# A change to a kernel

A Trainium2 kernel in raw Bass. Each change is traced through the code before it is run; then its result is given, and at the end why.

## The inputs

From the reference program:

~~~python
kernel_name = 'mk_xattn_seq_d4_seqx_r8_8b941d'
~~~

The reference program's inputs, by name, type and shape:

~~~text
x: float32 [8, 256, 256]
ctx_1024: float32 [8, 1601, 128]
pos_1xS: int32 [1, 256]
mask_BxS_ik0: int32 [8, 256]
mask_BxS2_bk0: bool [8, 1601]
L0_xattn_ln_in_w: float32 [256]
L0_xattn_ln_post_attn_w: float32 [256]
L0_xattn_ln_post_cross_w: float32 [256]
L0_xattn_v_qkv: float32 [256, 768]
L0_xattn_l_qkv: float32 [256, 768]
L0_xattn_v_dense: float32 [256, 256]
L0_xattn_l_dense: float32 [256, 256]
L0_xattn_cq_w: float32 [256, 128]
L0_xattn_ckv_w: float32 [128, 256]
L0_xattn_cdense_w: float32 [128, 256]
L0_xattn_v_gate: float32 [256, 688]
L0_xattn_v_up: float32 [256, 688]
L0_xattn_v_down: float32 [688, 256]
L0_xattn_l_gate: float32 [256, 688]
L0_xattn_l_up: float32 [256, 688]
L0_xattn_l_down: float32 [688, 256]
L1_xattn_ln_q_g: float32 [256]
L1_xattn_ln_q_b: float32 [256]
L1_xattn_Wq: float32 [256, 1024]
L1_xattn_Wkv: float32 [128, 2048]
L1_xattn_Wo: float32 [1024, 256]
L1_xattn_attn_gate: float32 [1]
L1_xattn_ln_ff_g: float32 [256]
L1_xattn_ln_ff_b: float32 [256]
L1_xattn_W1: float32 [256, 1024]
L1_xattn_W2: float32 [1024, 256]
L1_xattn_ff_gate: float32 [1]
L2_xattn_W_mem: float32 [256, 128]
L2_xattn_W_gate: float32 [256, 512]
L2_xattn_b_gate: float32 [256]
L2_xattn_norm_w: float32 [256]
L3_xattn_W_mem: float32 [256, 128]
L3_xattn_W_gate: float32 [256, 512]
L3_xattn_b_gate: float32 [256]
L3_xattn_norm_w: float32 [256]
~~~

## The kernel

This version passes the check below. Parts that the changes do not touch are left out, as marked.

~~~python
import numpy as np
import concourse.bass as bass
from concourse import mybir
from contextlib import ExitStack
F32, F32R, BF16 = mybir.dt.float32, mybir.dt.float32r, mybir.dt.bfloat16
I32, U8 = mybir.dt.int32, mybir.dt.uint8
ACT, ALU, AX = mybir.ActivationFunctionType, mybir.AluOpType, mybir.AxisListType
P = 128
B, S, D = 8, 256, 256
DC = D // P
C = 128
NK = 1601
KT = -(-NK // P)
KLAST = NK - (KT - 1) * P
NKP = NK + NK % 2
MW = -(-NKP // 4)
NC = 4
KCH = [(i * (NKP // 8 * 2), NKP // 8 * 2 if i < NC - 1 else NKP - i * (NKP // 8 * 2)) for i in range(NC)]
# ... lines 19 to 21 left out
NG = NH // 4
NP = NH // 2
# ... lines 24 to 42 left out
    def banks(self, name, n, width=512):
# ... lines 44 to 167 left out
    def values(self, sp, b):
        sp.dma_start(self.v[:, b % 2], self.v_d[b]).then_inc(self.v_loaded[b % 2], 16)
# ... lines 170 to 189 left out
        var_ready, ln_ready, rs_ready = ph.sem("var_ready"), ph.sem("ln_ready"), ph.sem("rs_ready")
# ... lines 191 to 193 left out
        v_ready, v_copied, v_set, out_free = (ph.sem(n) for n in ("v_ready", "v_copied", "v_set", "out_free"))
# ... lines 195 to 320 left out
PRIME = 4
# ... lines 322 to 324 left out
def counted(eng, sem, n):
    if isinstance(n, int) and n <= 0:
        return
    eng.wait_ge(sem, n + PRIME)
# ... lines 329 to 349 left out
def following(u, per):
    b, p, g, n = u
    if g + 1 < per:
        return b, p, g + 1, n + 1
    return None if isinstance(b, int) and b == B - 1 else (b + 1, 1 - p, 0, n + 1)
def self_attention(nc, c, ph, early, ahead_, out_d):
    with ph:
# ... lines 357 to 365 left out
        max_ready, maxed, negmax_ready, diag_ready = (ph.sem(n) for n in ("max_ready", "maxed", "negmax_ready", "diag_ready"))
        s0_ready, s1_ready, p0_ready, p1_ready = (ph.sem(n) for n in ("s0_ready", "s1_ready", "p0_ready", "p1_ready"))
        av_ready, av_copied, sum_ready, ln_ready, rsum_ready, out_ready = (
            ph.sem(n) for n in ("av_ready", "av_copied", "sum_ready", "ln_ready", "rsum_ready", "out_ready"))
        ROWS = (slice(0, 64), slice(64, P))
        def two_banks(ps, width):
            return ps[:].rearrange("p (i x) -> p i x", i=2)[:, :, 0:width]
        with nc.Block() as block:
# ... lines 374 to 408 left out
                def step(u, nxt):
                    b, p, g, n = u
                    pool.wait_ge(rsum_ready, n + 1 + PRIME)
                    pool.wait_ge(stored[g], b * 64 + PRIME)
                    nc.gpsimd.tensor_tensor(out[:, g], av[:, g % 2], rsum[:], ALU.mult).then_inc(out_ready, 1)
# ... lines 414 to 441 left out
            def _(dve):
# ... lines 443 to 461 left out
                def step(u, nxt):
                    if nxt and following(nxt, NG):
                        maxima(following(nxt, NG))
                each_unit(NG, ahead, step)
            @block.tensor
            def _(pe):
# ... lines 468 to 484 left out
                def scores(u, t):
                    b, p, g, n = u
                    lo, w = t * P, S - t * P
# ... lines 488 to 503 left out
                def values(u, t):
# ... lines 505 to 529 left out
                def step(u, nxt):
# ... lines 531 to 628 left out
def first_layer_output(nc, c, ph, early, ahead, x1_d, q_d):
    with ph:
# ... lines 631 to 637 left out
        ae0_ready, ae_ready, at_ready, x1_ready, sq_ready, var_ready, ln_ready, rs_ready, xn_ready = (
# ... lines 639 to 779 left out
def width(t):
    return P if t < KT - 1 else KLAST
class Cross0Early:
# ... lines 783 to 803 left out
    def context_chunk(self, nc, pool, c, b, p, i):
        keys, w = slice(KCH[i][0], KCH[i][0] + KCH[i][1]), KCH[i][1]
# ... lines 806 to 824 left out
def cross_attention_0(nc, src, c, ph, early, ahead_, out_d):
    with ph:
# ... lines 827 to 829 left out
        k_high = ph.sb("k_high", [P, 2, 2, 512], F32R)
        ks = ph.sb("ks", [P, NG, NKP], F32R)
        partmax, negmax = ph.sb("partmax", [P, 2, 2, 2, NC]), ph.sb("negmax", [P, 2, 4])
# ... lines 833 to 836 left out
        m_ps, s_ps, av_ps = ph.banks("m", 2, 1024), ph.banks("s", 3), ph.banks("av", 1)[0]
        stored, ln_ready = ph.sems2("stored"), ph.sem("ln_ready")
        kp_ready, k_high_ready, k_ready, vp_ready, cv_ready = (
            ph.sem(n) for n in ("kp_ready", "k_high_ready", "k_ready", "vp_ready", "cv_ready"))
        max_ready, maxed, negmax_ready, diag_ready, shift_ready, shifted = (
            ph.sem(n) for n in ("max_ready", "maxed", "negmax_ready", "diag_ready", "shift_ready", "shifted"))
        s_ready, probs_ready, probs_used, av_copied, sum_ready, rsum_ready, out_ready = (
            ph.sem(n) for n in ("s_ready", "probs_ready", "probs_used", "av_copied", "sum_ready", "rsum_ready", "out_ready"))
        NM = 4 * NC
        ROWS = (slice(0, 64), slice(64, P))
# ... lines 847 to 851 left out
        K_SET, K_SET_AHEAD, V_SET, SHIFT_SET, SUM_SET = (1, 1), (0, 1), (0, 1), 1, 1
        k_at, v_at, shift_at = {2: (0, 0), 3: (0, 1), 5: (1, 0), 6: (1, 1)}, 4, 11
        def tile(u, nxt, step):
            if step >= KT:
                u, step = nxt, step - KT
# ... lines 857 to 862 left out
        with nc.Block() as block:
            @block.sync
            def _(sp):
# ... lines 866 to 874 left out
                def step(u, nxt):
# ... lines 876 to 895 left out
            def _(pool):
                prime(pool, diag_ready, out_ready)
                def diagonals(u):
# ... lines 899 to 914 left out
                def step(u, nxt):
                    b, p, g, n = u
                    if nxt:
                        diagonals(nxt)
                    pool.wait_ge(rsum_ready, n + 1 + PRIME)
                    pool.wait_ge(stored[g % 2], (b * 2 + g // 2) * 64 + PRIME)
                    nc.gpsimd.tensor_tensor(out[:, g % 2], av[:], rsum[:], ALU.mult).then_inc(out_ready, 1)
                    if g == 0 and not (isinstance(b, int) and b == B - 1):
                        context_parts(b + 1, 1 - p)
                units(pool, NG, diagonals, step)
            @block.scalar
            def _(act):
# ... lines 927 to 936 left out
                def values(u, i):
# ... lines 938 to 964 left out
                def inverse_sum(u):
                    b, p, g, n = u
                    act.wait_ge(ln_ready, n + 1 + PRIME)
                    act.wait_ge(out_ready, n + PRIME)
                    nc.scalar.activation(rsum[:], ln_sum[:], ACT.Exp, scale=-1.0).then_inc(rsum_ready, 1)
# ... lines 970 to 1007 left out
                def step(u, nxt):
                    for t in range(2, KT + 1):
                        beside(u, nxt, t)
                    if nxt:
                        beside(nxt, following(nxt, NG), 1, u)
                    else:
                        log_sum(u)
                        inverse_sum(u)
                units(act, NG, ahead, step)
            @block.vector
            def _(dve):
                prime(dve, k_ready, maxed, negmax_ready, shifted, av_copied)
                def k_half(u, i, h, sets=K_SET):
                    b, p, g, n = u
                    k0, w = KCH[2 * i + h]
# ... lines 1023 to 1025 left out
                def maxima(u, q, sets=M_SET):
                    b, p, g, n = u
                    (jt, i), w = divmod(q, NC), KCH[q % NC][1]
                    if q == 0:
                        dve.wait_ge(negmax_ready, n * 2 - 1 + PRIME)
                    dve.wait_ge(max_ready, n * NM + q + 1 + PRIME)
                    if q == 8:
                        dve.wait_ge(negmax_ready, n * 2 + PRIME)
                    nc.vector.tensor_reduce(partmax[:, :, jt // 2, jt % 2, i:i + 1], m_pair(sets[q], w), AX.X, ALU.max
                                            ).then_inc(maxed, 1)
                def negative_maxima(u, j):
                    b, p, g, n = u
                    dve.wait_ge(maxed, n * NM + 8 * j + 8 + PRIME)
# ... lines 1039 to 1041 left out
                def add_shift(u):
                    b, p, g, n = u
                    dve.wait_ge(shift_ready, n + 1 + PRIME)
                    nc.vector.tensor_tensor(qd[:, g].rearrange("p j s -> p (j s)"), m_ps[SHIFT_SET][:, 0:2 * S],
                                            qd[:, g].rearrange("p j s -> p (j s)"), ALU.add).then_inc(shifted, 1)
                def copy_av(u):
                    b, p, g, n = u
                    dve.wait_ge(probs_used, (n + 1) * KT + PRIME)
                    dve.wait_ge(out_ready, n + PRIME)
                    nc.vector.tensor_copy(av[:], av_ps[:, 0:S]).then_inc(av_copied, 1)
# ... lines 1052 to 1071 left out
                def ahead(u):
                    second = following(u, NG)
# ... lines 1074 to 1088 left out
                def step(u, nxt):
                    for t in range(1, KT + 1):
                        beside(u, nxt, t)
                units(dve, NG, ahead, step)
            @block.tensor
            def _(pe):
                prime(pe, kp_ready, vp_ready, max_ready, shift_ready, s_ready, probs_used, sum_ready)
                pe.wait_ge(w_ready, 32)
                def k_chunk(u, i, h, sets=K_SET):
                    b, p, g, n = u
                    k0, w = KCH[2 * i + h]
                    if i == 0 and h == 0:
                        pe.wait_ge(wl_ready, 1)
                        pe.wait_ge(cl_ready, (b + 1) * NC + PRIME)
                    o, cols, keys = m_ps[sets[i]][:, h * 512:h * 512 + w], slice(g * P, (g + 1) * P), slice(k0, k0 + w)
                    nc.tensor.matmul(o, wk_hi[:, cols], c_hi[:, p, keys], start=True, stop=False)
                    nc.tensor.matmul(o, wk_hi[:, cols], c_lo[:, p, keys], start=False, stop=False)
                    nc.tensor.matmul(o, wk_lo[:, cols], c_hi[:, p, keys], start=False, stop=True).then_inc(kp_ready, 1)
# ... lines 1107 to 1113 left out
                def maxima(u, q, sets=M_SET):
# ... lines 1115 to 1117 left out
                    if q == 0:
                        pe.wait_ge(k_ready, (n + 1) * 4 + PRIME)
# ... lines 1120 to 1131 left out
                def scores(of_tile):
                    (b, p, g, n), t = of_tile
                    w = width(t)
                    if t == 0:
                        pe.wait_ge(shifted, n + 1 + PRIME)
                    for r in range(2):
                        k = g * KT * 2 + 2 * t + r
                        pe.wait_ge(probs_ready, b * NG * KT * 2 + (k - 2 if k > 2 else (-1, 0, 0)[k]) + PRIME)
                        nc.tensor.matmul(s_ps[bank(of_tile, r)][0:w], ks[ROWS[r], g, t * P:t * P + w], qd[ROWS[r], g],
                                         start=True, stop=True).then_inc(s_ready, 1)
                def values(of_tile):
                    (b, p, g, n), t = of_tile
                    w = width(t)
                    pe.wait_ge(probs_ready, (n * KT + t + 1) * 2 + PRIME)
# ... lines 1146 to 1152 left out
                def max_item(nxt, after, q):
                    n = nxt[3]
                    if q == 11 and nxt[2] == 0:
                        pe.wait_ge(cv_ready, nxt[0] * 2 + 1 + PRIME)
                    elif q == 15 and after:
                        pe.wait_ge(k_ready, after[3] * 4 + 4 + PRIME)
                    elif q == 15:
                        pe.wait_ge(ln_ready, n - 1 + PRIME)
                    else:
                        pe.wait_ge(maxed, n * NM + FREED[q] + PRIME)
                    maxima(nxt, q)
                def max_after_item(nxt, after, q):
                    if q < 2:
                        pe.wait_ge(maxed, nxt[3] * NM + 15 + q + PRIME)
                    elif q == 4:
                        pe.wait_ge(shifted, nxt[3] + 1 + PRIME)
                    else:
                        pe.wait_ge(maxed, after[3] * NM + FREED[q] + PRIME)
                    maxima(after, q)
                def key_item(nxt, after, i, h):
                    if i == 0 and h == 0:
                        pe.wait_ge(ln_ready, nxt[3] - 1 + PRIME)
                    elif i == 1 and nxt[2] == 0 and h == 0:
                        pe.wait_ge(cv_ready, nxt[0] * 2 + 2 + PRIME)
                    elif i == 1 and nxt[2]:
                        pe.wait_ge(k_ready, after[3] * 4 + h + 1 + PRIME)
                    k_chunk(after, i, h)
# ... lines 1180 to 1187 left out
                def ahead(u):
                    second = following(u, NG)
# ... lines 1190 to 1194 left out
                    for q in range(NM):
                        if q > 1:
                            pe.wait_ge(maxed, q - 1 + PRIME)
                        maxima(u, q, M_SET_AHEAD)
                    for i in range(2):
                        pe.wait_ge(maxed, NM - 1 + i + PRIME)
# ... lines 1201 to 1207 left out
                    for q in range(1, 7):
                        if q == 1:
                            pe.wait_ge(shifted, 1 + PRIME)
                        else:
                            pe.wait_ge(maxed, NM + q - 1 + PRIME)
# ... lines 1213 to 1215 left out
                def step(u, nxt):
                    b, p, g, n = u
                    after = nxt and following(nxt, NG)
                    for t in range(1, KT + 1):
                        now = tile(u, nxt, t)
                        soon = tile(u, nxt, t + 1)
                        items = max_at.get(t, ()) if nxt else ()
                        later = max_after_at.get(t, ()) if after else ()
                        first = 1 if t < 11 else 0
                        if soon:
                            scores(soon)
                        for q in items[:1]:
                            max_item(nxt, after, q)
                        if nxt and t == shift_at:
                            pe.wait_ge(maxed, (after[3] * NM + 2 if after else nxt[3] * NM + 16) + PRIME)
                            shift(nxt)
                        if after and t in k_at:
                            key_item(nxt, after, *k_at[t])
                        for q in later[:first]:
                            max_after_item(nxt, after, q)
                        if now:
                            values(now)
                        for q in items[1:]:
                            max_item(nxt, after, q)
                        if nxt and nxt[2] == 0 and t == v_at:
                            pe.wait_ge(maxed, nxt[3] * NM + 11 + PRIME)
                            values_made(nxt, 0)
                            pe.wait_ge(k_ready, after[3] * 4 + 2 + PRIME)
# ... lines 1244 to 1247 left out
                    if after:
                        pe.wait_ge(maxed, after[3] * NM + 5 + PRIME)
                    elif nxt:
                        pe.wait_ge(shifted, nxt[3] + 1 + PRIME)
                    else:
                        pe.wait_ge(ln_ready, n + PRIME)
# ... lines 1254 to 1257 left out
                units(pe, NG, ahead, step)
def v_share(g):
    lo = (0, 4, 7, 10, 13)
    return range(lo[g % 4], lo[g % 4 + 1])
# ... lines 1262 to 1270 left out
def cross_attention_1(nc, c, ph, early, ahead_, masked_d, out_d):
    with ph:
# ... lines 1273 to 1275 left out
        k_hi, k_lo = ph.sb("k_hi", [P, 2, NKP], F32R), ph.sb("k_lo", [P, 2, NKP], F32R)
        q_hi, q_lo, shf = (ph.sb(n, [P, 2, S], F32R) for n in ("q_hi", "q_lo", "shf"))
        v = ph.sb("v", [P, 2, KT, 512])
        partmax, negmax = ph.sb("partmax", [P, 4, NC]), ph.sb("negmax", [P, 4])
# ... lines 1280 to 1285 left out
        s_ps, r_ps, av_ps = ph.banks("s", 2, 1024), ph.banks("r", 3), ph.banks("av", 1)[0]
        loaded, stored, chunk_loaded = ph.sems2("loaded"), ph.sems2("stored"), [ph.sem(f"chunk_loaded{i}") for i in range(NC - 1)]
        ln_ready, bias_ready = ph.sem("ln_ready"), ph.sem("bias_ready")
        w_hi_ready, w_lo_ready = ph.sem("w_hi_ready"), ph.sem("w_lo_ready")
        kp_ready, kh_ready, k_ready, vp_ready, v_ready, qh_ready, q_ready = (
            ph.sem(n) for n in ("kp_ready", "kh_ready", "k_ready", "vp_ready", "v_ready", "qh_ready", "q_ready"))
        max_ready, maxed, negmax_ready, diag_ready, shift_ready, shifted = (
            ph.sem(n) for n in ("max_ready", "maxed", "negmax_ready", "diag_ready", "shift_ready", "shifted"))
        s_ready, probs_ready, probs_used, added, av_copied, sum_ready, rsum_ready, out_ready = (
            ph.sem(n) for n in ("s_ready", "probs_ready", "probs_used", "added", "av_copied", "sum_ready", "rsum_ready", "out_ready"))
# ... lines 1296 to 1307 stand in the diff
            b, p, g, n = u
# ... lines 1309 to 1317 stand in the diff
                return None
            return (half_batch[0] * 2 + half_batch[2]) * KT + share[j] + 1
        with nc.Block() as block:
            @block.sync
            def _(sp):
                prime(sp, *stored)
                def load(b, p):
                    counted(sp, probs_used, (b - 1) * NP * KT + EARLY - PRIME)
# ... lines 1326 to 1331 left out
                def ahead(u):
                    for i, (k0, width_) in enumerate(KCH):
                        keys = slice(k0, k0 + width_)
                        for part, dst in enumerate((c_hi, c_lo)):
                            sp.dma_start(dst[:, 0, keys].bitcast(F32), masked_d[0, :, part, keys]
                                         ).then_inc(chunk_loaded[i] if i < NC - 1 else loaded[0], 16)
                def step(u, nxt):
                    b, p, g, n = u
                    after = nxt and following(nxt, NP)
# ... lines 1341 to 1351 left out
                units(sp, NP, ahead, step)
# ... lines 1353 to 1355 left out
            def _(pool):
                prime(pool, added, added, q_ready, out_ready)
                def queries_low(u):
                    b, p, g, n = u
                    pool.wait_ge(qh_ready, n + 1 + PRIME)
                    nc.gpsimd.tensor_tensor(q_lo[:, g % 2], qp[:, g % 2], q_hi[:, g % 2], ALU.subtract).then_inc(q_ready, 1)
                def add(u, t):
                    b, p, g, n = u
                    w = width(t)
                    pool.wait_ge(probs_ready, n * KT + t + 1 + PRIME)
# ... lines 1366 to 1369 left out
                    slot = g * KT + t
                    left = probs[:, (slot - 1) % NPB] if t == 1 else acc[0:w, g % 2]
                    nc.gpsimd.tensor_tensor(acc[0:w, g % 2], left, probs[0:w, slot % NPB], ALU.add).then_inc(added, 1)
# ... lines 1373 to 1378 left out
                def step(u, nxt):
                    for t in range(4, KT):
                        add(u, t)
                    if nxt:
                        if following(nxt, NP):
                            queries_low(following(nxt, NP))
                        for t in range(1, 4):
                            add(nxt, t)
                    result(u)
                def ahead(u):
                    queries_low(u)
                    queries_low(following(u, NP))
                    for t in range(1, 4):
                        add(u, t)
                units(pool, NP, ahead, step)
            @block.scalar
            def _(act):
                act.preload_act_table_set(EXP_LN)
                prime(act, kh_ready, v_ready, probs_ready, av_copied, ln_ready, rsum_ready)
                act.wait_ge(w_ready, 16)
# ... lines 1399 to 1410 stand in the diff
                    n = (b * 2 + h) * KT + t
                    act.wait_ge(vp_ready, n + 1 + PRIME)
# ... lines 1413 to 1427 stand in the diff
                    b, p, g, n = u
                    act.wait_ge(probs_used, (n + 1) * KT + EARLY)
                    act.wait_ge(out_ready, n + PRIME)
                    nc.scalar.activation(av[:], av_ps[:, 0:S], ACT.Copy).then_inc(av_copied, 1)
                def inverse_sum(u):
                    b, p, g, n = u
                    act.wait_ge(sum_ready, n + 1 + PRIME)
                    nc.scalar.activation(ln_sum[:], r_ps[SUM_BANK][:, 0:S], ACT.Ln).then_inc(ln_ready, 1)
                    act.wait_ge(ln_ready, n + 1 + PRIME)
                    act.wait_ge(out_ready, n + PRIME)
                    nc.scalar.activation(rsum[:], ln_sum[:], ACT.Exp, scale=-1.0).then_inc(rsum_ready, 1)
# ... lines 1439 to 1480 stand in the diff
                prime(dve, k_ready, qh_ready, maxed, negmax_ready, diag_ready, shifted)
                for part in range(2):
                    cols = slice(part * NP * P, (part + 1) * NP * P)
                    dve.wait_ge(w_hi_ready, part + 1)
                    nc.vector.tensor_tensor(w_lo[:, cols], w[:, cols], w_hi[:, cols], ALU.subtract).then_inc(w_lo_ready, 1)
                def queries(u):
                    b, p, g, n = u
                    if g == 0:
                        counted(dve, probs_ready, (b - 1) * NP * KT)
                        nc.vector.tensor_scalar(bias[:, p], c["key_bias"][:, b, :], 1.0, None, ALU.mult).then_inc(bias_ready, 1)
                    dve.wait_ge(q_loaded[g % 2], (b * (NP // 2) + g // 2 + 1) * 16)
# ... lines 1492 to 1511 stand in the diff
                    dve.wait_ge(maxed, (n + 1) * NM + PRIME)
                    dve.wait_ge(diag_ready, n + PRIME)
                    nc.vector.tensor_reduce(negmax[:], partmax[:], AX.X, ALU.max, negate=True).then_inc(negmax_ready, 1)
                    dve.wait_ge(negmax_ready, n + 1 + PRIME)
                    dve.wait_ge(shift_ready, n + PRIME)
                    nc.vector.tensor_tensor(diag[:].rearrange("p j (t s) -> p (j t) s", t=2),
                                            c["ident"][:].unsqueeze(1).to_broadcast([P, 4, P]),
                                            negmax[:].unsqueeze(2).to_broadcast([P, 4, P]), ALU.mult).then_inc(diag_ready, 1)
                def copy_shift(u):
                    b, p, g, n = u
                    dve.wait_ge(shift_ready, n + 1 + PRIME)
                    nc.vector.tensor_copy(shf[:, g % 2], r_ps[SHIFT_BANK][:, 0:S]).then_inc(shifted, 1)
                def ahead(u):
# ... lines 1525 to 1563 stand in the diff
                        pe.wait_ge(chunk_loaded[i], 32)
                    elif i == 0 or isinstance(n, int) and n == 0:
# ... lines 1566 to 1572 stand in the diff
                def v_tile(hb, t, ps):
                    b, p, h = hb
                    w = width(t)
                    pe.wait_ge(loaded[p], half(b, p) * 32 + 32)
                    pe.wait_ge(w_lo_ready, 2)
                    o, cols, keys = ps[0:w], slice(NP * P + h * 512, NP * P + h * 512 + 512), slice(t * P, t * P + w)
# ... lines 1579 to 1585 stand in the diff
                    if q % 4 == 0:
# ... lines 1587 to 1593 stand in the diff
                    pe.wait_ge(diag_ready, n + 1 + PRIME)
                    for h in range(2):
                        last = nc.tensor.matmul(r_ps[SHIFT_BANK][:, 0:S], c["sel_r"][:, 2 * h], diag[:, h],
                                                start=(h == 0), stop=(h == 1))
                    last.then_inc(shift_ready, 1)
# ... lines 1599 to 1612 stand in the diff
                            nc.tensor.matmul(o[h], k_hi[ROWS[h], x, keys], q_lo[ROWS[h], x], start=False, stop=False)
                        for h in range(2):
                            nc.tensor.matmul(o[h], k_lo[ROWS[h], x, keys], q_hi[ROWS[h], x], start=False, stop=False)
# ... lines 1616 to 1624 stand in the diff
                            pe.wait_ge(v_ready, (b * 2 + g // 4 + 1) * KT + PRIME)
                            pe.wait_ge(av_copied, n + PRIME)
                        for h in range(2):
                            d0 = g % 4 * P + h * XHD
# ... lines 1629 to 1631 left out
                def sums(u):
                    b, p, g, n = u
                    pe.wait_ge(added, (n + 1) * (KT - 1) + EARLY)
                    for h in range(2):
                        last = nc.tensor.matmul(r_ps[SUM_BANK][h * XHD:(h + 1) * XHD, 0:S], c["ones"][:, 0:XHD], acc[:, g % 2, h],
                                                start=True, stop=True)
                    last.then_inc(sum_ready, 1)
                def ahead(u):
                    second = following(u, NP)
# ... lines 1641 to 1743 stand in the diff
        self.src, self.cross_d, self.x1_d = src, cross_d, x1_d
        self.wa, self.w_gate = ph.sb("wa", [P, D]), ph.sb("wi0", [P, DC, -(-FF0 // P) * P])
        self.at, self.x1 = ph.sb("at", [P, 2, S]), ph.sb("x1", [P, 2, DC, S])
# ... lines 1747 to 1753 left out
def first_layer_tail(nc, src, c, ph, early, ahead_, masked_d, x3_d, q_d):
# ... lines 1755 to 1757 left out
    with ph:
# ... lines 1759 to 1768 left out
        in_ps, out_ps, at_ps, stat_ps, pr_ps = (
            ph.banks("in", 3), ph.banks("out", 1)[0], ph.banks("at", 1)[0], ph.banks("stat", 1)[0], ph.banks("pr", 2))
        VAR_C, VAR_A = slice(0, S), slice(S, 2 * S)
# ... lines 1772 to 1787 left out
        with nc.Block() as block:
            @block.sync
            def _(sp):
                for k, n in enumerate(("v_up", "l_gate", "l_up")):
# ... lines 1792 to 1794 left out
                for e, n in enumerate(("v_down", "l_down")):
# ... lines 1796 to 2046 left out
def second_layer_tail(nc, src, c, ph, early, ahead_, x5_d, q_d):
    KH = FF1 // P
    NH_ = KH // 2
    with ph:
# ... lines 2051 to 2062 left out
        attended, x4_ready, mean_ready, xc_ready, sq_ready, var_ready, ln_ready, rs_ready, xs_ready, xn_ready = (
# ... lines 2064 to 2255 left out
class MemoryEarly:
# ... lines 2257 to 2275 left out
    def keys(self, sp, b):
# ... lines 2277 to 2279 left out
    def values(self, sp, b):
        sp.dma_start(self.cn[:, b % 4], self.src["ctx_n"][b]).then_inc(self.values_loaded[b % 4], 16)
# ... lines 2282 to 2289 left out
def memory_layers(nc, src, c, ph, early, out_d):
# ... lines 2291 to 2293 left out
    SLOTS = [range(t, min(t + 2, KT)) for t in range(0, KT, 2)]
    NS = len(SLOTS)
    NM = 2 * NC
    with ph:
# ... lines 2298 to 2302 left out
        partmax, negmax = ph.sb("partmax", [P, 2, NC]), ph.sb("negmax", [P, 2])
# ... lines 2304 to 2310 left out
        s_ps, max_ps, av_ps = ph.banks("s", 3), ph.banks("max", 2), ph.banks("av", 1)[0]
        g0_ps, g1_ps = ph.banks("g0", 1)[0], ph.banks("g1", 1)[0]
        b_ready, stored = ph.sem("b_ready"), ph.sems2("stored")
        max_ready, maxed, negmax_ready, diag_ready = (
            ph.sem(n) for n in ("max_ready", "maxed", "negmax_ready", "diag_ready"))
        s_ready, probs_ready, probs_used, added, av_copied = (
            ph.sem(n) for n in ("s_ready", "probs_ready", "probs_used", "added", "av_copied"))
        sum_ready, ln_ready, rsum_ready, mem_ready, mcp_ready, mc_ready, gp_ready, e_ready = (
# ... lines 2319 to 2333 left out
        with nc.Block() as block:
# ... lines 2335 to 2402 left out
            def _(act):
# ... lines 2404 to 2413 left out
                def exponential(j, s):
# ... lines 2415 to 2423 left out
                def copy_av(j):
                    act.wait_ge(probs_used, (j + 1) * NS)
                    wait(act, mem_ready, j)
                    nc.scalar.activation(av[:], av_ps[:, 0:S], ACT.Copy).then_inc(av_copied, 1)
                def inverse_sum(j):
                    act.wait_ge(sum_ready, j + 1)
                    nc.scalar.activation(ln_sum[:], g1_ps[:, 0:S], ACT.Ln).then_inc(ln_ready, 1)
                    act.wait_ge(ln_ready, j + 1)
                    wait(act, mem_ready, j)
                    nc.scalar.activation(rsum[:], ln_sum[:], ACT.Exp, scale=-1.0).then_inc(rsum_ready, 1)
# ... lines 2434 to 2487 left out
            def _(dve):
                for k in range(2):
                    nc.vector.tensor_scalar(neg_b[:, k], c[layers[k] + "_bgate"][:], -1.0, None, ALU.mult).then_inc(b_ready, 1)
                def maxima(j, m):
                    if m == 0:
                        wait(dve, negmax_ready, j)
                    dve.wait_ge(max_ready, j * NM + m + 1)
                    nc.vector.tensor_reduce(partmax[:, m // NC, m % NC:m % NC + 1], max_ps[m % 2][:, 0:KCH[m % NC][1]], AX.X, ALU.max
                                            ).then_inc(maxed, 1)
                def diagonals(j):
# ... lines 2498 to 2543 left out
            def _(pe):
                def maxima(j, m):
                    layer, b = ORDER[j]
                    k0, w = KCH[m % NC]
# ... lines 2548 to 2555 left out
                def scores(j, s):
# ... lines 2557 to 2569 left out
                def values(j, s):
# ... lines 2571 to 2810 left out
    for width in (SHD, CHD):
# ... lines 2812 to 2834 left out
~~~

## The check

Each version is built for the chip and then run in the instruction-level simulator with its race detector on. The run must end, and the outputs must be finite and agree with the reference within bounds. A version can fail by a data race, a semaphore race, a deadlock, NaN or inf, wrong values, a read of memory that it has not written, or a refusal by the build. The simulator fills memory that was never written with NaN and refuses most reads of bytes that still belong to an earlier tile.

## Change 1, to the kernel above

~~~diff
--- before.py
+++ after.py
@@ -1296,12 +1296,12 @@
         NM = 4 * NC
         EARLY = 2 * PRIME
         ROWS = (slice(0, 64), slice(64, P))
-        SETS = [range(t, min(t + 2, KT)) for t in range(0, KT, 2)]
-        NS = len(SETS)
-        K_BANK, V_BANK, SHIFT_BANK, SUM_BANK = (2, 1, 0, 2), (0, 2, 0, 1), 1, 1
-        MAX_BANK = (0, 1, 2, 0, 2, 0, 1, 2, 1, 2, 0, 1, 0, 1, 2, 0)
-        SETS_READ = (2, 4, 5, 7)
-        v_at, k_at = {1: (0,), 4: (1,), 6: (2, 3)}, {2: 0, 3: 1, 4: 2, 5: 3}
+        SETS = [range(lo, hi) for lo, hi in ((0, 2), (2, 4), (4, 6), (6, 7), (7, 9), (9, 10), (10, 12), (12, 13))]
+        GROUPS = [range(0, 4), range(4, 7), range(7, 10), range(10, 13)]
+        NS, NQ = len(SETS), len(GROUPS)
+        K_BANK, V_BANK, SHIFT_BANK, SUM_BANK = (1, 1, 1, 1), 2, 0, 0
+        MAX_BANK = (0, 1, 2, 0) * 4
+        K_BANK_AHEAD, MAX_BANK_AHEAD = (2, 1, 0, 2), (0, 1, 2, 0, 2, 0, 1, 2, 1, 2, 0, 1, 0, 1, 2, 0)
         def ahead_bank(t):
             return s_ps[t // 2 % 2][:, t % 2 * 512:t % 2 * 512 + 512]
         def next_half(u):
@@ -1309,9 +1309,9 @@
             if g < NP // 2:
                 return b, p, 1
             return None if isinstance(b, int) and b == B - 1 else (b + 1, 1 - p, 0)
-        def value_tiles(u, s):
+        def value_tile(u, j):
             half_batch, share = next_half(u), v_share(u[2])
-            return [(half_batch, share[j], j) for j in v_at.get(s, ()) if j < len(share)] if half_batch else []
+            return (half_batch, share[j]) if half_batch and j < len(share) else None
         def value_count(u, j):
             half_batch, share = next_half(u), v_share(u[2])
             if half_batch is None or j >= len(share):
@@ -1399,12 +1399,12 @@
                 for part in range(2):
                     cols = slice(part * NP * P, (part + 1) * NP * P)
                     nc.scalar.activation(w_hi[:, cols], w[:, cols], ACT.Copy).then_inc(w_hi_ready, 1)
-                def k_high(u, i):
+                def k_high(u, i, banks=K_BANK):
                     b, p, g, n = u
                     k0, w = KCH[i]
                     act.wait_ge(kp_ready, n * NC + i + 1 + PRIME)
-                    counted(act, s_ready, (n - 2) * NS + SETS_READ[i])
-                    nc.scalar.activation(k_hi[:, g % 2, k0:k0 + w], r_ps[K_BANK[i]][:, 0:w], ACT.Copy).then_inc(kh_ready, 1)
+                    counted(act, s_ready, (n - 2) * NS + 2 * i + 2)
+                    nc.scalar.activation(k_hi[:, g % 2, k0:k0 + w], r_ps[banks[i]][:, 0:w], ACT.Copy).then_inc(kh_ready, 1)
                 def v_tile(hb, t, ps):
                     b, p, h = hb
                     w = width(t)
@@ -1413,15 +1413,16 @@
                     if t == 0:
                         counted(act, probs_used, (b * 2 + h - 1) * 4 * KT + EARLY - PRIME)
                     nc.scalar.activation(v[0:w, h, t], ps[0:w], ACT.Copy).then_inc(v_ready, 1)
-                def exponential(u, t):
-                    b, p, g, n = u
-                    w, number, s = width(t), n * KT + t, t // 2
+                def exponential(u, s, t):
+                    b, p, g, n = u
+                    w, number = width(t), n * KT + t
                     if t == 0 and g == 0:
                         act.wait_ge(bias_ready, b + 1)
                     act.wait_ge(s_ready, n * NS + s + 1 + PRIME)
                     act.wait_ge(probs_used, number - NPB + 1 + EARLY)
                     act.wait_ge(added, n * (KT - 1) + (t - NPB + 1 if t < NPB else max(t - NPB, 1)) + EARLY)
-                    src_ = s_ps[(g * NS + s) % 2][0:w].rearrange("p (h x) -> p h x", h=2)[:, :, t % 2 * S:t % 2 * S + S]
+                    k = t - SETS[s][0]
+                    src_ = s_ps[s % 2][0:w].rearrange("p (h x) -> p h x", h=2)[:, :, k * S:k * S + S]
                     nc.scalar.activation(probs[0:w, (g * KT + t) % NPB], src_, ACT.Exp,
                                          scale=XHD ** -0.5, bias=bias[0:w, p, t:t + 1]).then_inc(probs_ready, 1)
                 def copy_av(u):
@@ -1439,42 +1440,35 @@
                 def ahead(u):
                     second = following(u, NP)
                     for i in range(NC):
-                        k_high(u, i)
+                        k_high(u, i, K_BANK_AHEAD)
                     for t in range(KT):
                         v_tile((0, 0, 0), t, ahead_bank(t))
-                    for i in range(3):
-                        k_high(second, i)
-                    for t in SETS[0]:
-                        exponential(u, t)
-                    k_high(second, 3)
-                def slot(u, nxt, s):
+                    for i in range(NC):
+                        k_high(second, i, K_BANK_AHEAD)
+                def phase(u, nxt, k, before):
                     after = nxt and following(nxt, NP)
-                    made = value_tiles(u, s)
-                    if s == NS - 1:
-                        for hb, t, j in made:
-                            v_tile(hb, t, r_ps[V_BANK[j]])
-                    if s + 1 < NS:
-                        for t in SETS[s + 1]:
-                            exponential(u, t)
-                    elif nxt:
-                        for t in SETS[0]:
-                            exponential(nxt, t)
-                    if after and s in k_at:
-                        k_high(after, k_at[s])
-                    if s < NS - 1:
-                        for hb, t, j in made:
-                            v_tile(hb, t, r_ps[V_BANK[j]])
-                    if s == NS - 1:
+                    for s in (2 * k, 2 * k + 1):
+                        for t in SETS[s]:
+                            exponential(u, s, t)
+                    if after:
+                        k_high(after, k)
+                    made = value_tile(u, k)
+                    if made:
+                        v_tile(*made, r_ps[V_BANK])
+                    if before:
+                        copy_av(before)
+                        inverse_sum(before)
+                def step(u, nxt):
+                    for k in range(1, NQ):
+                        phase(u, nxt, k, None)
+                    if nxt:
+                        phase(nxt, following(nxt, NP), 0, u)
+                    else:
                         copy_av(u)
-                def step(u, nxt):
-                    for s in range(1, NS):
-                        slot(u, nxt, s)
-                    if nxt:
-                        slot(nxt, following(nxt, NP), 0)
-                    inverse_sum(u)
+                        inverse_sum(u)
                 def start(u):
                     ahead(u)
-                    slot(u, following(u, NP), 0)
+                    phase(u, following(u, NP), 0, None)
                 units(act, NP, start, step)
             @block.vector
             def _(dve):
@@ -1492,20 +1486,20 @@
                     counted(dve, s_ready, (n - 1) * NS)
                     dve.wait_ge(q_ready, n - 1 + PRIME)
                     nc.vector.tensor_copy(q_hi[:, g % 2], qp[:, g % 2]).then_inc(qh_ready, 1)
-                def k_low(u, i):
+                def k_low(u, i, banks=K_BANK):
                     b, p, g, n = u
                     k0, w = KCH[i]
                     dve.wait_ge(kh_ready, n * NC + i + 1 + PRIME)
-                    nc.vector.tensor_tensor(k_lo[:, g % 2, k0:k0 + w], r_ps[K_BANK[i]][:, 0:w],
+                    nc.vector.tensor_tensor(k_lo[:, g % 2, k0:k0 + w], r_ps[banks[i]][:, 0:w],
                                             k_hi[:, g % 2, k0:k0 + w], ALU.subtract).then_inc(k_ready, 1)
-                def maxima(u, q):
+                def maxima(u, q, banks=MAX_BANK):
                     b, p, g, n = u
                     i, th = divmod(q, 4)
                     m = th % 2 * 2 + th // 2
                     if q == 0:
                         dve.wait_ge(negmax_ready, n + PRIME)
                     dve.wait_ge(max_ready, n * NM + q + 1 + PRIME)
-                    nc.vector.tensor_reduce(partmax[:, m, i:i + 1], r_ps[MAX_BANK[q]][:, 0:KCH[i][1]], AX.X, ALU.max
+                    nc.vector.tensor_reduce(partmax[:, m, i:i + 1], r_ps[banks[q]][:, 0:KCH[i][1]], AX.X, ALU.max
                                             ).then_inc(maxed, 1)
                 def diagonals(u):
                     b, p, g, n = u
@@ -1525,39 +1519,33 @@
                     second = following(u, NP)
                     queries(u)
                     for i in range(NC):
-                        k_low(u, i)
+                        k_low(u, i, K_BANK_AHEAD)
                     for q in range(NM):
-                        maxima(u, q)
+                        maxima(u, q, MAX_BANK_AHEAD)
                     diagonals(u)
                     copy_shift(u)
-                    for i in range(3):
-                        k_low(second, i)
                     queries(second)
-                    k_low(second, 3)
+                    for i in range(NC):
+                        k_low(second, i, K_BANK_AHEAD)
                 def step(u, nxt):
                     if not nxt:
                         return
-                    b, p, g, n = u
                     after = following(nxt, NP)
-                    for q in range(0, 12):
-                        maxima(nxt, q)
-                    if after:
-                        k_low(after, 0)
-                    for q in range(12, 16):
-                        maxima(nxt, q)
-                    diagonals(nxt)
-                    if after:
-                        k_low(after, 1)
-                        k_low(after, 2)
+                    for k in range(NQ):
+                        for q in range(4 * k, 4 * k + 4):
+                            maxima(nxt, q)
+                        if k == NQ - 1:
+                            diagonals(nxt)
+                        if after:
+                            k_low(after, k)
                     copy_shift(nxt)
                     if after:
-                        k_low(after, 3)
                         queries(after)
                 units(dve, NP, ahead, step)
             @block.tensor
             def _(pe):
                 prime(pe, kp_ready, vp_ready, max_ready, shift_ready, s_ready, probs_used, probs_used, sum_ready)
-                def k_chunk(u, i):
+                def k_chunk(u, i, banks=K_BANK):
                     b, p, g, n = u
                     k0, w = KCH[i]
                     if isinstance(n, int) and n == 0 and i < NC - 1:
@@ -1566,7 +1554,7 @@
                         pe.wait_ge(loaded[p], half(b, p) * 32 + 32)
                     if i == 0:
                         pe.wait_ge(w_lo_ready, 1)
-                    o, cols, keys = r_ps[K_BANK[i]][:, 0:w], slice(g * P, g * P + P), slice(k0, k0 + w)
+                    o, cols, keys = r_ps[banks[i]][:, 0:w], slice(g * P, g * P + P), slice(k0, k0 + w)
                     nc.tensor.matmul(o, w_hi[:, cols], c_hi[:, p, keys], start=True, stop=False)
                     nc.tensor.matmul(o, w_hi[:, cols], c_lo[:, p, keys], start=False, stop=False)
                     nc.tensor.matmul(o, w_lo[:, cols], c_hi[:, p, keys], start=False, stop=True).then_inc(kp_ready, 1)
@@ -1579,7 +1567,7 @@
                     nc.tensor.matmul(o, c_hi[:, p, keys], w_hi[:, cols], start=True, stop=False)
                     nc.tensor.matmul(o, c_hi[:, p, keys], w_lo[:, cols], start=False, stop=False)
                     nc.tensor.matmul(o, c_lo[:, p, keys], w_hi[:, cols], start=False, stop=True).then_inc(vp_ready, 1)
-                def maxima(u, q):
+                def maxima(u, q, banks=MAX_BANK):
                     b, p, g, n = u
                     (i, th), (k0, w) = divmod(q, 4), KCH[q // 4]
                     t, h = divmod(th, 2)
@@ -1587,7 +1575,7 @@
                         pe.wait_ge(kh_ready, n * NC + i + 1 + PRIME)
                     if q == 0:
                         pe.wait_ge(qh_ready, n + 1 + PRIME)
-                    nc.tensor.matmul(r_ps[MAX_BANK[q]][:, 0:w], q_hi[ROWS[h], g % 2, t * P:(t + 1) * P],
+                    nc.tensor.matmul(r_ps[banks[q]][:, 0:w], q_hi[ROWS[h], g % 2, t * P:(t + 1) * P],
                                      k_hi[ROWS[h], g % 2, k0:k0 + w], start=True, stop=True).then_inc(max_ready, 1)
                 def shift(u):
                     b, p, g, n = u
@@ -1599,14 +1587,14 @@
                 def scores(u, s):
                     b, p, g, n = u
                     x = g % 2
-                    pe.wait_ge(probs_ready, n * KT + (2 * s - 2 if s else -1) + PRIME)
+                    pe.wait_ge(probs_ready, n * KT + (SETS[s - 2][-1] + 1 if s > 1 else s - 1) + PRIME)
                     if s == 0:
                         pe.wait_ge(shifted, n + 1 + PRIME)
                         pe.wait_ge(q_ready, n + 1 + PRIME)
                         pe.wait_ge(k_ready, (n + 1) * NC + PRIME)
-                    for t in SETS[s]:
+                    for k, t in enumerate(SETS[s]):
                         w, keys = width(t), slice(t * P, t * P + width(t))
-                        o = [s_ps[(g * NS + s) % 2][0:w, h * 512 + t % 2 * S:h * 512 + t % 2 * S + S] for h in range(2)]
+                        o = [s_ps[s % 2][0:w, h * 512 + k * S:h * 512 + k * S + S] for h in range(2)]
                         for h in range(2):
                             nc.tensor.matmul(o[h], k_hi[ROWS[h], x, keys], q_hi[ROWS[h], x], start=True, stop=False)
                         for h in range(2):
@@ -1616,9 +1604,9 @@
                         for h in range(2):
                             last = nc.tensor.matmul(o[h], c["ones_r"][ROWS[h], 0:w], shf[ROWS[h], x], start=False, stop=True)
                     last.then_inc(s_ready, 1)
-                def values(u, s):
-                    b, p, g, n = u
-                    for t in SETS[s]:
+                def values(u, k):
+                    b, p, g, n = u
+                    for t in GROUPS[k]:
                         w = width(t)
                         pe.wait_ge(probs_ready, n * KT + t + 1 + PRIME)
                         if t == 0:
@@ -1641,103 +1629,85 @@
                     for i in range(NC):
                         if i == 3:
                             pe.wait_ge(k_ready, 1 + PRIME)
-                        k_chunk(u, i)
+                        k_chunk(u, i, K_BANK_AHEAD)
                     for q in range(NM):
                         if q < 3:
                             pe.wait_ge(k_ready, (3, 2, 4)[q] + PRIME)
                         else:
                             pe.wait_ge(maxed, MAX_FREED[q] + PRIME)
-                        maxima(u, q)
+                        maxima(u, q, MAX_BANK_AHEAD)
                         if q < KT:
                             if q > 3:
                                 pe.wait_ge(v_ready, q - 3 + PRIME)
                             v_tile((0, 0, 0), q, ahead_bank(q))
                     pe.wait_ge(maxed, 15 + PRIME)
-                    k_chunk(second, 0)
+                    k_chunk(second, 0, K_BANK_AHEAD)
+                    k_chunk(second, 1, K_BANK_AHEAD)
                     pe.wait_ge(maxed, NM + PRIME)
                     shift(u)
                     pe.wait_ge(shifted, 1 + PRIME)
-                    k_chunk(second, 1)
-                    k_chunk(second, 2)
+                    k_chunk(second, 2, K_BANK_AHEAD)
+                    pe.wait_ge(k_ready, NC + 1 + PRIME)
+                    k_chunk(second, 3, K_BANK_AHEAD)
                     pe.wait_ge(v_ready, KT + PRIME)
-                    scores(u, 0)
-                    pe.wait_ge(k_ready, NC + 1 + PRIME)
-                    k_chunk(second, 3)
                 MAX_FREED = {3: 1, 4: 3, 5: 4, 6: 2, 7: 5, 8: 7, 9: 8, 10: 6, 11: 9, 12: 11, 13: 12, 14: 10, 15: 13}
-                def max_pair(u, nxt, j, before):
-                    n = nxt[3]
-                    for q in (2 * j, 2 * j + 1):
-                        if q == 0:
-                            pe.wait_ge(k_ready, n * NC + 3 + PRIME)
-                            if before and value_count(before, 2) is not None:
-                                pe.wait_ge(v_ready, value_count(before, 2) + PRIME)
-                        elif q == 1:
-                            pe.wait_ge(shifted, n + PRIME)
-                            if before and value_count(before, 3) is not None:
-                                pe.wait_ge(v_ready, value_count(before, 3) + PRIME)
-                        elif q == 2:
-                            pe.wait_ge(k_ready, n * NC + 4 + PRIME)
-                        else:
-                            pe.wait_ge(maxed, n * NM + MAX_FREED[q] + PRIME)
-                        if q == 6:
-                            pe.wait_ge(ln_ready, n - 1 + PRIME)
-                        if q == 10 and value_count(u, 0) is not None:
-                            pe.wait_ge(v_ready, value_count(u, 0) + PRIME)
-                        if q == 14 and following(nxt, NP):
-                            pe.wait_ge(k_ready, (n + 1) * NC + 1 + PRIME)
-                        maxima(nxt, q)
-                def value_item(u, nxt, hb, t, j):
-                    if j < 2:
-                        pe.wait_ge(maxed, nxt[3] * NM + (6, 15)[j] + PRIME)
-                    elif j == 3:
-                        pe.wait_ge(shifted, nxt[3] + 1 + PRIME)
-                    elif following(nxt, NP):
-                        pe.wait_ge(k_ready, (nxt[3] + 1) * NC + 3 + PRIME)
-                    v_tile(hb, t, r_ps[V_BANK[j]])
-                def key_item(u, after, i):
-                    n = after[3] - 1
-                    if i < 3:
-                        pe.wait_ge(maxed, n * NM + (10, 14, 16)[i] + PRIME)
-                    elif value_count(u, 1) is not None:
-                        pe.wait_ge(v_ready, value_count(u, 1) + PRIME)
-                    k_chunk(after, i)
-                def slot(u, nxt, s, before):
+                def value_made(u, j):
+                    (b, p, h), t = value_tile(u, j)
+                    return (b * 2 + h) * KT + t + 1
+                def max_item(u, nxt, q, before):
+                    n, after, k = nxt[3], following(nxt, NP), q // 4
+                    if q == 0:
+                        pe.wait_ge(shifted, n + PRIME)
+                        pe.wait_ge(k_ready, (n + 1) * NC + PRIME)
+                    elif q == 2 and before and value_tile(before, NQ - 1):
+                        pe.wait_ge(v_ready, value_made(before, NQ - 1) + PRIME)
+                    elif q == 4:
+                        pe.wait_ge(ln_ready, n - 1 + PRIME)
+                        pe.wait_ge(maxed, n * NM + 4 + PRIME)
+                    elif q % 4 == 1 and k and after:
+                        pe.wait_ge(k_ready, (n + 1) * NC + k + PRIME)
+                    elif q % 4 == 2 and k and value_tile(u, k - 1):
+                        pe.wait_ge(v_ready, value_made(u, k - 1) + PRIME)
+                    elif q > 2:
+                        pe.wait_ge(maxed, n * NM + (q, q - 3, q - 3, q - 2)[q % 4] + PRIME)
+                    maxima(nxt, q)
+                def phase(u, nxt, k, before):
                     after = nxt and following(nxt, NP)
-                    if nxt and s < 4:
-                        max_pair(u, nxt, 2 * s, before)
-                    if s == NS - 1:
-                        for hb, t, j in value_tiles(u, s):
-                            value_item(u, nxt, hb, t, j)
-                    if s + 1 < NS:
-                        scores(u, s + 1)
-                    elif nxt:
-                        scores(nxt, 0)
-                    if nxt and s < 4:
-                        max_pair(u, nxt, 2 * s + 1, before)
-                    if nxt and s == 5:
-                        if after:
-                            pe.wait_ge(k_ready, after[3] * NC + 2 + PRIME)
+                    if nxt:
+                        max_item(u, nxt, 4 * k, before)
+                        max_item(u, nxt, 4 * k + 1, before)
+                    scores(u, 2 * k)
+                    if nxt:
+                        max_item(u, nxt, 4 * k + 2, before)
+                        max_item(u, nxt, 4 * k + 3, before)
+                    scores(u, 2 * k + 1)
+                    if after:
+                        pe.wait_ge(maxed, nxt[3] * NM + 4 * k + 2 + PRIME)
+                        k_chunk(after, k)
+                    made = value_tile(u, k)
+                    if made:
+                        pe.wait_ge(maxed, nxt[3] * NM + 4 * k + 3 + PRIME)
+                        v_tile(*made, r_ps[V_BANK])
+                    if nxt and k == NQ - 1:
                         shift(nxt)
-                    if after and s in k_at:
-                        key_item(u, after, k_at[s])
-                    if s < NS - 1:
-                        for hb, t, j in value_tiles(u, s):
-                            value_item(u, nxt, hb, t, j)
-                    values(u, s)
-                    if s == 0 and before:
+                    if k:
+                        values(u, k - 1)
+                    elif before:
+                        values(before, NQ - 1)
                         if nxt:
-                            pe.wait_ge(maxed, nxt[3] * NM + 2 + PRIME)
+                            pe.wait_ge(maxed, nxt[3] * NM + 4 + PRIME)
                         sums(before)
                 def step(u, nxt):
-                    for s in range(1, NS):
-                        slot(u, nxt, s, None)
+                    for k in range(1, NQ):
+                        phase(u, nxt, k, None)
                     if nxt:
-                        slot(nxt, following(nxt, NP), 0, u)
+                        phase(nxt, following(nxt, NP), 0, u)
                     else:
+                        values(u, NQ - 1)
                         sums(u)
                 def start(u):
                     ahead(u)
-                    slot(u, following(u, NP), 0, None)
+                    phase(u, following(u, NP), 0, None)
                 units(pe, NP, start, step)
 class Tail0Early:
     def __init__(self, ph, src, cross_d, x1_d):
~~~

### Trace

1. Hunks in order.
- Constants: SETS becomes 8 uneven sets of 13 tiles and GROUPS has 4. K_BANK is all 1, V_BANK 2, SHIFT_BANK and SUM_BANK 0, MAX_BANK (0,1,2,0)*4. The old K_BANK and MAX_BANK remain as *_AHEAD.
- value_tile replaces value_tiles.
- Scalar: k_high takes banks and a new s_ready count, exponential takes s and reads s_ps[s % 2], and phases replace slots.
- Vector: banks arguments, with ahead and step reordered.
- Tensor: banks arguments, scores wait and slot, values by GROUPS, ahead order, max_item, phase.

2. Tiles and chunks. NKP = 1602, so KCH is 0-400, 400-800, 800-1200, 1200-1602. SETS is {0,1},{2,3},{4,5},{6},{7,8},{9},{10,11},{12}, covering 0..12 once. GROUPS {0-3},{4-6},{7-9},{10-12} equal set pairs 2k, 2k+1. Scores write at h*512 + k*S with k at most 1, and exponential reads k = t - SETS[s][0] at the same offset. The two h row tiles go to different banks. The k=0 accumulation is finished before k=1 starts in a bank, so first_mm clearing bits (the Trainium skill's PSUM page) harms nothing.

3. Is s_ps overwritten early? scores waits for probs_ready n*KT + SETS[s-2][-1]+1. s=2 gives 2, s=3 gives 4, s=5 gives 7, s=7 gives 10: each the end of set s-2. s=0 gives -1, tile 11 of the former unit (set 6, slot 0). s=1 gives 0, tile 12 (set 7, slot 1). With NS = 8 the parity repeats per unit. The first unit follows the ahead value tiles in s_ps, and `pe.wait_ge(v_ready, KT + PRIME)` comes first.

4. Is k_hi overwritten while scores of unit n-2 read it? The wait is (n-2)*8 + 2i+2. i=0 needs tiles to 3: sets 0,1, count 2. i=1 needs keys below 800, tile 6, set 3, count 4. i=2 needs tile 9, set 5, count 6. i=3 takes all 8. Each matches. For n=1 the counts are -6..0, skipped by counted. k_lo is written only after kh_ready, so it inherits the order.

5. Bank 0, nxt number n. q=0 follows shift of the former unit: `shifted, n + PRIME` covers its copy. q=3 waits maxed 1 (item 0). sums(before) waits maxed n*NM+4, so item 3 is read. q=4 waits ln_ready n-1, exactly the Ln of before (number n-2), plus maxed 4. q=7 waits 5, q=8 waits 8, q=11 waits 9, q=12 waits 12, q=15 waits 13. shift waits diag_ready n+1, after all 16 maxima. Bank 0 has no unguarded reuse.

6. Bank 1. q=1 relies on k_ready (n+1)*NC taken at q=0: chunk 3 of nxt is read out. k_chunk(after,k) waits maxed 4k+2, so item 4k+1 is read. q=5,9,13 wait k_ready (n+1)*NC + 1,2,3, the chunks of after made in the previous phase. With no after they wait maxed q-3 = 2,6,10, which covers items 1,5,9. Scalar and Vector both read bank 1, but k_low waits kh_ready, so no collision.

7. Bank 2. v_tile waits maxed 4k+3, item 4k+2. q=6,10,14 wait v_ready of value_made(u,k-1), else maxed 3,7,11. q=2 waits for the tile of before at j=3, existing only for g%4==0 (shares 4,3,3,3). With no such tile the last user is item 14 of the former unit, covered by shifted n since copy_shift follows maxima on Vector. value_made is (b*2+h)*KT+t+1, and tiles come ascending, so the counts agree.

8. Ahead. Bank 2's last maximum is q=14 and bank 1's is q=13, so maxed 15 frees both for second chunks 0 and 1. shift(u) in bank 0 waits maxed 16 (q=15). Chunk 2 (bank 0) waits shifted 1. Chunk 3 (bank 2) waits k_ready NC+1. Scalar reads chunks in order after 13 value tiles. Vector does diagonals, copy_shift, queries(second), then k_low 0..3, and nothing there before k_low 3 waits on chunk 3. The first phase has n=1, so q=0 waits k_ready 8 and frees all three banks.

9. Could the engines cycle? Phase 0 of u on Tensor: maxima, scores 0 and 1, chunk, value tile, then values(before,3) and sums(before). None needs Scalar work of the same phase. Scalar's exponentials 0..3 may wait for probs_used from values(before,3), which Tensor reaches. NPB's value is left out. Tried with 4: t=3 needs n*KT, supplied at the end of phase 0. t=6 needs 3, from values(u,0) in phase 1. t=9 needs 6, from group 1 in phase 2. t=12 needs 9, from group 2 in phase 3. Those stand after scores 2k+1, whose waits concern sets already permitted. A larger NPB only loosens them.

10. Phase 3 closer. shift(nxt) stands before values(u,2) on Tensor and needs diagonals, which Vector issues before k_low(after,3). With NPB = 4, had diagonals come after it, k_high(after,3) behind exponential 12 behind values(u,2) would form a ring. `if k == NQ - 1: diagonals(nxt)` precedes k_low, so the ring is open. copy_shift follows k_low(after,3), whose inputs do not need shifted.

11. Pool. It runs adds 4..12 of u, queries_low(after), adds 1..3 of nxt, then result(u). qh_ready of after comes from Vector at the end of its step, fed by Scalar phase 3. Result(u) needs copy_av and inverse_sum in phase 0 of nxt, after exponentials 0..3 there. Exponentials 0..3 with NPB 4 need at most added n*(KT-1), the former unit's adds. sums(before) needs adds that Pool reaches unaided. Unseen add lines 1366-1369 are not judged.

12. v and av. A v_tile with t=0 waits probs_used for (b*2+h-1)*4 units. For h=1 at g=0 this includes values(before,3), which stands after v_tile on Tensor but does not wait for its copy. values(u,0) is in phase 1 and waits av_copied n. copy_av(before) is in Scalar phase 0. The half's tiles finish by phase 2 or 3 of g=3 and g=7.

13. End of kernel. Without nxt, phases issue only scores and values. sums(before) into bank 0 follows scores(u,0), which waited shifted n+1. The last sums(u) comes after probs_ready of all tiles, and Scalar issued tiles 4..12 of those behind its own wait on ln_ready for before. Removed names (v_at, k_at, SETS_READ, value_tiles) have no printed user left, and value_count is unused.

14. Weighing. No printed wait is short and no cycle appears. The riskiest new access is the q=4 maximum into bank 0, shared with sums and their Ln read; `pe.wait_ge(ln_ready, n - 1 + PRIME)` with maxed n*NM+4 closes it. The remaining doubt is in the omitted Pool and Sync lines. The forecast is a pass.

Verdict before the run: it passes the check (chance of passing: 85 in 100).

### Result

The version passed the check. It also gave the right result on a Trainium2 chip.

## Why change 1 passed

A near version failed with a data race:

~~~text
PsumBankConflict: PSUM bank conflict (core 0): PE WRITE(cross1_r0) and the earlier DVE READ(cross1_r0) both use PSUM bank 4, partitions 0-31, and nothing orders them: the earlier instruction is DVE instruction #1516 and engine PE is only synchronized with DVE instructions through #1515.
Prior Instruction I-23030 : DVE TensorReduce wait:S[cross1_max_ready]>=R[DVE_tmp_23027] out=[dt.float32@cross1_partmax_set+12:[[16, 128], [1, 1]]] in=[dt.float32@cross1_r0_set:[[512, 128], [1, 400]]] op=AluOpType.max axis=AxisListType.X  update:S[cross1_maxed]++1
[cut]
~~~

From that version to this one:

~~~diff
--- before.py
+++ after.py
@@ -1664,4 +1664,5 @@
                     elif q == 4:
                         pe.wait_ge(ln_ready, n - 1 + PRIME)
+                        pe.wait_ge(maxed, n * NM + 4 + PRIME)
                     elif q % 4 == 1 and k and after:
                         pe.wait_ge(k_ready, (n + 1) * NC + k + PRIME)
~~~

The rule is the PSUM page's bank collision: a TensorE write and a VectorE read of one bank and quadrant must be ordered. `MAX_BANK = (0, 1, 2, 0) * 4` sends items 3 and 4 both to `r_ps[0]`, so item 4 must follow Vector's reduction of item 3.

In steady units `sums(before)` already waits for `nxt[3] * NM + 4` between them. The first phase, `phase(u, following(u, NP), 0, None)`, skips sums. There Tensor has only `4 * k + 2` before `k_chunk` and `4 * k + 3` before `v_tile`, so it has seen maxed n*NM+3. The other wait at q=4, `ln_ready, n - 1`, concerns Scalar's Ln read and does not order Tensor behind Vector's reduction of item 3. The line `pe.wait_ge(maxed, n * NM + 4 + PRIME)` supplies the missing count.

The near version lacks exactly that line. Its message names a PE write to `cross1_r0` against a DVE TensorReduce, with PE synchronized one instruction short, through #1515 of #1516. The output at `cross1_partmax_set+12` with 400 columns is m=3, i=0, which is q=3. That the writing matmul is q=4, right after the opening phase, is likely: the message does not name it.

This version passed in the simulator and gave the right result on the chip; the near version on a chip is not run.

The trace in hindsight. Step 5 decided it, with "plus maxed 4" at q=4, and step 14 named that same line as the one that closes the riskiest access. Neither singled out the opening phase, the one place where `sums(before)` does not already give count 4. Step 9 tried NPB = 4 as a guess, and step 10's ring leans on it; step 11 rested on left-out Pool lines. The pass settles those doubts for the simulator's check, and the chip's right result agrees.

To carry over. When a PSUM bank rotation is changed, check each reuse also in the first phase, where an optional step such as `sums(before)` is skipped and its wait on the bank's reader goes with it.
